# A change to a kernel

A Trainium2 kernel in raw Bass. Each change is traced through the code before it is run; then its result is given, and at the end why.

## The inputs

The reference program's inputs, by name, type and shape:

~~~text
x: float32 [8, 256, 128]
ctx_1024: float32 [8, 256, 128]
L0_attn_w_qkv: float32 [384, 128]
L0_attn_b_qkv: float32 [384]
L0_attn_w_out: float32 [128, 128]
L0_attn_b_out: float32 [128]
L0_xattn_gamma_x: float32 [128]
L0_xattn_beta_x: float32 [128]
L0_xattn_gamma_l: float32 [128]
L0_xattn_beta_l: float32 [128]
L0_xattn_Wq: float32 [128, 512]
L0_xattn_Wkv: float32 [128, 1024]
L0_xattn_Wo: float32 [512, 128]
L0_ffn_router_w: float32 [8, 128]
L0_ffn_W1: float32 [8, 128, 512]
L0_ffn_b1: float32 [8, 512]
L0_ffn_W2: float32 [8, 512, 128]
L0_ffn_b2: float32 [8, 128]
~~~

## The kernel

This version passes the check below. Parts that the changes do not touch are left out, as marked.

~~~python
import math
from contextlib import ExitStack
import numpy as np
import concourse.bass as bass
from concourse import mybir
ALU = mybir.AluOpType
ACT = mybir.ActivationFunctionType
AX = mybir.AxisListType.X
F32 = mybir.dt.float32
F16 = mybir.dt.float16
BF16 = mybir.dt.bfloat16
I32 = mybir.dt.int32
P = 128
NB, S, D = 8, 256, 128
NT = NB * S // P
NH, DH = 16, 8
XH, XD = 8, 64
INNER = XH * XD
KC = 2 * S // P
NE, FF = 8, 512
FC = FF // P
# ... lines 22 to 29 left out
def shape_constants():
    c = np.zeros((P, C_END), np.float32)
    c[:, C_ID:C_ID + P] = np.eye(P)
    half = XD // 2
# ... lines 34 to 45 left out
class Step:
    def __init__(self, t=None, r=None):
        self.t = t
        if r is None:
            self.f, self.a, self.b, self.c = t + 1, t, t - 1, t - 2
            self.F, self.A, self.B, self.C = (0 <= n < NB for n in (t + 1, t, t - 1, t - 2))
        else:
            self.f, self.a, self.b, self.c = r + 3, r + 2, r + 1, r
            self.F = self.A = self.B = self.C = True
            self.t = None
# ... lines 56 to 67 stand in the diff
        u += ["oT", "att"] * self.A + ["pT3", "o2T0", "o2T1", "xo"] * self.B
        return u
    def use(self, name):
        here = self.uses()
        at = here.index(name)
        bank = at % 2
        local = at // 2
        def rises(t):
            n = len(Step(t).uses())
            return (n + 1 - bank) // 2
        if self.t is not None:
            return bank, sum(rises(t) for t in range(-1, self.t)) + local
        before = sum(rises(t) for t in range(-1, 2))
        return bank, self.r * rises(2) + (before + local)
def each_step(engine, body):
    for t in (-1, 0, 1):
        body(Step(t))
    with engine.Fori(0, 5) as r:
        body(Step(r=r))
    for t in (7, 8, 9):
        body(Step(t))
def wait(engine, sem, value):
    if not isinstance(value, int) or value > 0:
        engine.wait_ge(sem, value)
def build(nc, x, ctx_in, wqkv, bqkv, wout, bout, gam, wq, wk, wks, wv, wo, wr, w1, b1, w2, b2, cst, sel, out):
    ctx = ExitStack()
    with ctx:
        def sb(name, shape, dt=F32):
            return ctx.enter_context(nc.sbuf_tensor(name, shape, dt))
        def pb(name, shape, dt=F32):
            return ctx.enter_context(nc.psum_tensor(name, shape, dt))
        def sem(name):
            return ctx.enter_context(nc.semaphore(name))
        xs = sb("xs", [P, NT, D])
        cx = sb("cx", [P, NT, D])
        vall = sb("vall", [P, NT, D])
        y3 = vall
        yT = cx[:, :, :].rearrange("p t d -> p (t d)")
# ... lines 106 to 110 left out
        gam_s = sb("gam_s", [P, 4])
        wq_s = sb("wq_s", [P, INNER])
        wk_s = sb("wk_s", [P, INNER])
        wks_s = sb("wks_s", [P, INNER])
        wv_s = sb("wv_s", [P, INNER])
# ... lines 116 to 132 left out
        mv2 = sb("mv2", [P, 4, 2])
        var4 = sb("var4", [P, 4])
        lv4 = sb("lv4", [P, 4])
        rs4 = sb("rs4", [P, 4])
        xn = sb("xn", [P, 2, D])
        xnT = sb("xnT", [P, S])
        qk = sb("qk", [P, 2, 2 * D])
        ss = sb("ss", [P, 2, 2, NH])
        l2 = sb("l2", [P, 2, 2, NH])
        qn = sb("qn", [P, 2, 2, D])
        sq = qn[:, :, :, :].rearrange("p k c d -> p k (c d)")
# ... lines 144 to 146 left out
        X = sb("X", [P, NH, 2, S])
        L = sb("L", [P, NH, 2, S])
        ncol = sb("ncol", [P, NH, 2])
        rcol = sb("rcol", [P, NH, 2])
        vp = sb("vp", [P, NH, 2, DH + 2])
        aoT = sb("aoT", [P, 4, S])
        den = sb("den", [P, 2, NH])
        rden = sb("rden", [P, 2, NH])
        o = sb("o", [P, 2, D])
        oT = sb("oT", [P, S])
        cn = sb("cn", [P, 2, D])
        cT = sb("cT", [P, S])
# ... lines 159 to 172 stand in the diff
        mT = sb("mT", [XH, S], BF16)
        E = sb("E", [P, 2, KC, S])
        sel_f = E[:, :, :, :].rearrange("p a b c -> p (a b c)")[0:XH, 0:XH * P]
        rpv = sb("rpv", [P, 2, 4])
        oh = sb("oh", [XD + 1, 4, S])
        o2 = sb("o2", [P, 2, INNER])
        o2T = sb("o2T", [P, 4, S])
        yn = sb("yn", [P, 2, D])
        yTs = sb("yTs", [P, S])
        Xf = X[:, :, :, :].rearrange("p a b c -> p (a b c)")
        w1_s = Xf[:, 0:NE * FF].rearrange("p (e f) -> p e f", e=NE)
        w2_s = Xf[:, NE * FF:2 * NE * FF].rearrange("p (e c d) -> p e c d", e=NE, c=FC)
# ... lines 185 to 188 left out
        G = Lf[:, 2 * NT * P:4 * NT * P].bitcast(BF16).rearrange("p (r q) -> p r q", r=4)
        o2f = o2[:, :, :].rearrange("p a b -> p (a b)")
        probs, tmp8, hot = (o2f[:, n * NT * NE:(n + 1) * NT * NE].rearrange("p (t e) -> p t e", t=NT) for n in range(3))
        hotb = o2f[:, 768:768 + NT * NE // 2].bitcast(BF16).rearrange("p (t e) -> p t e", t=NT)
        dest = o2f[:, 832:832 + NT].bitcast(I32)
        r16 = o2f[:, 848:848 + 6 * NT].rearrange("p (n t) -> p n t", n=6)
        eqd = o2f[:, 512:512 + 2 * P].rearrange("p (r q) -> p r q", r=2)
        zero = aoT[:, :, :].rearrange("p g q -> p (g q)")[:, 0:CAP]
# ... lines 197 to 204 stand in the diff
        psW = pb("psW", [P, 2, 512])
        psC = pb("psC", [P, 2, 512])
        psS = pb("psS", [P, KC, S])
        psA = pb("psA", [P, 512])
        psP = pb("psP", [P, 512])
        psAg = psA[:, :].rearrange("p (g q) -> p g q", g=2)
        psPh = psP[:, :].rearrange("p (h q) -> p h q", h=2)
        ring = [psC[:, 0, :], psC[:, 1, :], psS[:, 0:2, :].rearrange("p a b -> p (a b)"),
                psS[:, 2:4, :].rearrange("p a b -> p (a b)")]
        psR = psA[:, 0:NT * NE].rearrange("p (t e) -> p t e", t=NT)
        x_loaded, ctx_loaded, attn_w_loaded = sem("x_loaded"), sem("ctx_loaded"), sem("attn_w_loaded")
        xattn_w_loaded, exp_b_loaded, exp_w_loaded = sem("xattn_w_loaded"), sem("exp_b_loaded"), sem("exp_w_loaded")
        dve_consts = sem("dve_consts")
        x_var_ready, x_rs_ready = sem("x_var_ready"), sem("x_rs_ready")
        work_filled = [sem(f"work_filled{n}") for n in range(2)]
        work_read = [sem(f"work_read{n}") for n in range(2)]
        xn_ready, ss_ready, l2_ready, stack_ready = sem("xn_ready"), sem("ss_ready"), sem("l2_ready"), sem("stack_ready")
        cos_done, clip_done, ln_done, diff_done = sem("cos_done"), sem("clip_done"), sem("ln_done"), sem("diff_done")
        act_chain, kern_done, vp_ready, av_done = sem("act_chain"), sem("kern_done"), sem("vp_ready"), sem("av_done")
        ao_stored, o_ready, oh_stored = sem("ao_stored"), sem("o_ready"), sem("oh_stored")
# ... lines 225 to 231 stand in the diff
        zeroed, scattered = sem("zeroed"), sem("scattered")
        xin_loaded = [sem(f"xin_loaded{n}") for n in range(4)]
        xinT_filled, xinT_ready = sem("xinT_filled"), sem("xinT_ready")
        h_filled, h_stored, y_filled, y_stored = sem("h_filled"), sem("h_stored"), sem("y_filled"), sem("y_stored")
        gathered, final_ready, out_done = sem("gathered"), sem("final_ready"), sem("out_done")
        y_saved = [sem(f"y_saved{n}") for n in range(2)]
        block = ctx.enter_context(nc.Block())
        def W(s, name):
            bank, n = s.use(name)
            return bank, n, psW[:, bank, :]
        blocks = [(0, blk) for blk in range(4)] + [(e, 0) for e in range(1, NE)]
        def store_hidden(eng, m, first):
# ... lines 244 to 247 left out
            for c in range(first, FC, 2):
                eng.wait_ge(h_filled, FC * m + c + 1)
                dst, src, bias = hT[m % 2][:, c, 0:width], ring[c][:, 0:width], b1_s[:, e, c:c + 1]
                if first == 0:
                    eng.activation(dst, src, ACT.Relu, bias=bias).then_inc(h_even, 1)
                else:
                    eng.tensor_scalar(dst, src, bias, 0.0, ALU.add, ALU.max).then_inc(h_odd, 1)
        h_even, h_odd = sem("h_even"), sem("h_odd")
        ybank = [psP[:, :], psW[:, 1, :]]
        @block.sync
        def _(sp):
            sp.dma_start(xs[:, :, :], x.rearrange("(t p) d -> p t d", p=P)).then_inc(x_loaded, 16)
            for dst, src in ((cst_s, cst), (wqkv_s, wqkv), (bqkv_s, bqkv), (wout_s, wout), (bout_s, bout)):
                sp.dma_start(dst[:, :], src).then_inc(attn_w_loaded, 16)
            sp.dma_start(cx[:, :, :], ctx_in.rearrange("(t p) d -> p t d", p=P)).then_inc(ctx_loaded, 16)
            for dst, src in ((gam_s, gam), (wk_s, wk), (wks_s, wks), (wv_s, wv), (wq_s, wq), (sel_f, sel), (wr_s, wr)):
                sp.dma_start(dst if dst is sel_f else dst[:, :], src).then_inc(xattn_w_loaded, 16)
            sp.dma_start(wo_s[:, :, :], wo.rearrange("(c p) d -> p c d", p=P)).then_inc(xattn_w_loaded, 16)
            sp.dma_start(b1_s[:, :, :], b1.rearrange("p (e c) -> p e c", e=NE)).then_inc(exp_b_loaded, 16)
            sp.dma_start(b2_s[:, :], b2).then_inc(exp_b_loaded, 16)
            sp.wait_ge(dve_consts, 1)
# ... lines 269 to 290 stand in the diff
                if e > 4:
                    sp.wait_ge(xinT_filled, e - 4)
                row = (e - 1) * CAP
                sp.dma_start(xin[:, r, 0:2, :], x_slots[row:row + 2 * P, :].rearrange("(c p) d -> p c d", p=P))\
                  .then_inc(xin_loaded[r], 16)
                sp.dma_start(xin[0:CAP - 2 * P, r, 2, :], x_slots[row + 2 * P:row + CAP, :]).then_inc(xin_loaded[r], 16)
            for e in range(1, NE):
                r = e % 2
                sp.wait_ge(y_stored, 4 + e)
# ... lines 300 to 302 left out
                sp.dma_start(y_slots[row + 2 * P:row + CAP, :], yo[0:CAP - 2 * P, r, 2, :]).then_inc(y_saved[r], 16)
            out_v = out.rearrange("(t p) d -> p t d", p=P)
            for n in range(4):
                sp.wait_ge(final_ready, n + 1)
                sp.dma_start(out_v[:, 4 * n:4 * n + 4, :], xs[:, 4 * n:4 * n + 4, :]).then_inc(out_done, 16)
            sp.wait_ge(out_done, 64)
            for r in range(2):
                sp.wait_ge(y_saved[r], 32 * len(range(r or 2, NE, 2)))
            sp.wait_ge(zeroed, 16 * 7)
# ... lines 312 to 323 stand in the diff
            for t in range(NT):
                pool.indirect_dma_start(x_slots, bass.IndirectOffsetOnAxis(ap=dest[:, t:t + 1], axis=0),
                                        y3[:, t, :], None, bounds_check=SLOTS - 1, oob_is_err=False)\
                    .then_inc(scattered, 16)
            for r in range(2):
                pool.wait_ge(y_saved[r], 32 * len(range(r or 2, NE, 2)))
            pool.wait_ge(y_stored, 4)
            for t in range(NT):
                pool.indirect_dma_start(res[:, t, :], None, y_slots,
                                        bass.IndirectOffsetOnAxis(ap=dest[:, t:t + 1], axis=0),
                                        bounds_check=SLOTS - 1, oob_is_err=False).then_inc(gathered, 16)
        @block.scalar
        def _(act):
# ... lines 337 to 341 left out
            def head(s, h):
                act.wait_ge(scores_done, s.b * XH + h + 1)
                wait(act, pv_done, s.b * XH + h - 1)
                act.activation(E[:, h % 2, :, :], psS[:, :, :], ACT.Exp).then_inc(exps_done, 1)
            def store_head(s, h):
                act.wait_ge(pv_done, s.b * XH + h + 1)
                if h >= 4:
                    bank, u, _ = W(s, f"pT{h // 2 - 2}")
                    act.wait_ge(work_filled[bank], u + 1)
                act.activation(oh[:, h % 4, :], psPh[0:XD + 1, h % 2, :], ACT.Copy).then_inc(oh_stored, 1)
            def inv_std(c, var, rs, value):
                act.wait_ge(var, value)
                act.activation(lv4[:, c:c + 2], var4[:, c:c + 2], ACT.Ln)
# ... lines 355 to 367 stand in the diff
                        act.wait_ge(clip_done, s.a * 8 + 2 * g + 2)
                        act.activation(L[:, hs, :, :], X[:, hs, :, :], ACT.Ln, bias=1.0)
                        act.activation(X[:, hs, :, :], X[:, hs, :, :], ACT.Ln, bias=1.0, scale=-1.0)\
# ... lines 371 to 387 stand in the diff
                        act.wait_ge(diff_done, s.a * 4 + g + 1)
                        xg = X[:, 4 * g:4 * g + 4, :, :]
                        act.activation(xg, xg, ACT.Tanh, scale=0.25).then_inc(act_chain, 1)
                    for g in range(4):
                        act.wait_ge(act_chain, s.a * 12 + g + 1)
                        xg = X[:, 4 * g:4 * g + 4, :, :]
# ... lines 394 to 399 left out
                def kernel_value(g):
                    act.wait_ge(act_chain, s.a * 12 + 8 + g + 1)
                    xg = X[:, 4 * g:4 * g + 4, :, :]
                    act.activation(xg, xg, ACT.Exp, scale=DECAY).then_inc(kern_done, 1)
# ... lines 404 to 427 left out
        def norm_pair(dve, dst, src, mean, rs, done):
            for c in range(2):
                last = dve.tensor_scalar(dst(c), src(c), mean(c), rs(c), ALU.subtract, ALU.mult)
            last.then_inc(done, 1)
        @block.vector
        def _(dve):
            dve.memset(zero[:, :], 0.0).then_inc(dve_consts, 1)
# ... lines 435 to 450 left out
            dve.tensor_scalar(lnvar[:, :], mv[:, :, 1], LN_EPS, None, ALU.add).then_inc(x_var_ready, 1)
# ... lines 452 to 455 left out
            dve.tensor_copy(sel_s[:, :], sel_f).then_inc(dve_consts, 1)
            dve.wait_ge(x_rs_ready, 1)
            def flat(ap):
                return ap.rearrange("p a b -> p (a b)")
            def body(s):
                def filled(name):
# ... lines 462 to 467 stand in the diff
                              lambda c: lnrs[:, bass.ds(2 * s.f + c, 1)], xn_ready)
                if s.B:
# ... lines 470 to 475 stand in the diff
                if s.B:
# ... lines 477 to 548 stand in the diff
                if s.F:
                    dve.wait_ge(l2_ready, s.f + 1)
                    for kind in range(2):
                        dve.tensor_tensor(
                            qn[:, kind, :, :].rearrange("p c (h d) -> p c h d", h=NH),
                            qk[:, :, kind * D:kind * D + D].rearrange("p c (h d) -> p c h d", h=NH),
                            l2[:, :, kind, :].rearrange("p c (h a) -> p c h a", a=1).to_broadcast([P, 2, NH, DH]), ALU.mult)
                    dve.drain()
                    def twice(ap):
                        return ap.rearrange("p g (a d) -> p g a d", a=1).to_broadcast([P, 2 * NH, 2, DH])
                    for kind in range(2):
                        unit = qn[:, kind, :, :].rearrange("p c (h d) -> p (c h) d", h=NH)
                        high = stack[:, kind, :, 0:3:2, :] if kind == 0 else stack[:, kind, :, 0:2, :]
                        dve.tensor_copy(high, twice(unit))
                    dve.drain()
                    for kind in range(2):
                        unit = qn[:, kind, :, :].rearrange("p c (h d) -> p (c h) d", h=NH)
                        low = stack[:, kind, :, 1:4:2, :] if kind == 0 else stack[:, kind, :, 2:4, :]
                        last = dve.tensor_tensor(low, twice(unit), twice(stack[:, kind, :, 0, :]), ALU.subtract)
                    last.then_inc(stack_ready, 1)
                if s.B:
                    for n in range(2 * XH):
                        read, w = filled(f"mx{n}")
                        dve.tensor_reduce(out=mx[:, n % 2, n // 2:n // 2 + 1], in_=w, op=ALU.max, axis=AX).then_inc(read, 1)
                    dve.drain()
                    dve.tensor_scalar(negm[:, :, :], mx[:, :, :], -1.0, None, ALU.mult).then_inc(negm_ready, 1)
                if s.F:
                    for name, dst in (("qS", qT), ("kS", kT)):
                        read, w = filled(name)
                        dve.tensor_copy(dst[:, :, :].rearrange("p a b -> p (a b)"), w.bitcast(F16)).then_inc(read, 1)
                if s.B:
                    read, w = filled("mT")
                    dve.tensor_copy(mT[:, :], w[0:XH, :].bitcast(BF16)[:, 0:S]).then_inc(read, 1)
                def norm_heads(n):
                    read, w = filled(f"pT{n}")
                    heads = w[:, 0:4 * (XD + 1)].rearrange("p (h q d) -> p h q d", h=2, q=2)
                    dve.reciprocal(rpv[:, n % 2, :].rearrange("p (h q) -> p h q", h=2), heads[:, :, :, XD])
                    dve.drain()
                    dst = o2[:, :, 2 * n * XD:(2 * n + 2) * XD].rearrange("p q (h d) -> p h q d", h=2)
                    dve.tensor_tensor(dst, heads[:, :, :, 0:XD],
                                      rpv[:, n % 2, :].rearrange("p (h q a) -> p h q a", h=2, a=1).to_broadcast([P, 2, 2, XD]),
                                      ALU.mult).then_inc(read, 1)
                def statistics(c, sources, scale, shift, ready):
                    dve.drain()
                    for n, src in enumerate(sources):
                        dve.bn_stats(st2[:, c + n, :], src)
                    dve.drain()
                    for n in range(2):
# ... lines 597 to 616 stand in the diff
                            dve.wait_ge(cos_done, s.f * 8 + 2 * g + pair + 1)
                            dve.tensor_scalar(X[:, 4 * g + 2 * pair:4 * g + 2 * pair + 2, :, :].rearrange("p a b c -> p (a b c)"),
# ... lines 619 to 629 stand in the diff
                    norm_heads(1)
                if s.A:
                    aos = []
                    for q in range(2):
                        read, w = filled(f"ao{q}")
                        aos.append((read, w.rearrange("p (h d) -> p h d", h=NH)))
                        dve.tensor_scalar(den[:, q, :], aos[q][1][:, :, DH + 1], 1e-12, None, ALU.mult)
                    dve.drain()
                    for q in range(2):
                        dve.tensor_tensor(den[:, q, :], den[:, q, :], aos[q][1][:, :, DH], ALU.max)
# ... lines 640 to 642 left out
                    for q in range(2):
                        dve.tensor_tensor(o[:, q, :].rearrange("p (h d) -> p h d", h=NH), aos[q][1][:, :, 0:DH],
                                          rden[:, q, :].rearrange("p (h a) -> p h a", a=1).to_broadcast([P, NH, DH]),
                                          ALU.mult).then_inc(aos[q][0], 1)
# ... lines 647 to 649 left out
                if s.A:
                    read, w = filled("oT")
                    dve.tensor_copy(oT[:, :], w[:, 0:S]).then_inc(read, 1)
                    read, w = filled("att")
                    xa = xs[:, bass.ds(2 * s.a, 2), :]
                    dve.tensor_tensor(xa, xa,
                                      w[:, 0:S].rearrange("p (c d) -> p c d", c=2), ALU.add).then_inc(read, 1)
                    statistics(0, [flat(xs[:, bass.ds(2 * s.a + c, 1), :]) for c in range(2)],
                               1.0 + LN_EPS, LN_EPS * LN_EPS, x1_var_ready)
                if s.B:
                    norm_heads(3)
                    for n in range(2):
                        read, w = filled(f"o2T{n}")
                        dve.tensor_copy(o2T[:, 2 * n:2 * n + 2, :].rearrange("p a b -> p (a b)"), w).then_inc(read, 1)
                    read, w = filled("xo")
                    xo_t = xs[:, bass.ds(2 * s.b, 2), :]
                    dve.tensor_tensor(xo_t, xo_t, w[:, 0:S].rearrange("p (c d) -> p c d", c=2), ALU.add).then_inc(read, 1)
# ... lines 667 to 734 left out
            def store_inputs(m):
                e = blocks[m][0]
                dve.wait_ge(xinT_filled, e)
                if e > 2:
                    dve.wait_ge(h_filled, FC * (m - 1))
# ... lines 740 to 761 left out
            for n in range(4):
                dve.wait_ge(gathered, 16 * NT) if n == 0 else None
                dve.tensor_tensor(xs[:, 4 * n:4 * n + 4, :], xs[:, 4 * n:4 * n + 4, :],
                                  res[:, 4 * n:4 * n + 4, :], ALU.add).then_inc(final_ready, 1)
        @block.tensor
        def _(pe):
            pe.wait_ge(attn_w_loaded, 80)
            pe.wait_ge(dve_consts, 2)
            def body(s):
                def fill(name):
                    bank, u, w = W(s, name)
                    wait(pe, work_read[bank], u)
                    return work_filled[bank], w
                def stored(name):
                    bank, u, _ = W(s, name)
                    pe.wait_ge(work_read[bank], u + 1)
                def turn(name, src, ready, value):
                    pe.wait_ge(ready, value)
                    full, w = fill(name)
# ... lines 781 to 790 stand in the diff
                        if c == 0:
                            stored("xnT")
# ... lines 793 to 798 stand in the diff
                            stored("ctxT")
# ... lines 800 to 826 stand in the diff
                        mm = pe.matmul(w[:, c * NE:(c + 1) * NE], yTs[:, c * P:(c + 1) * P], wr_s[:, :],
# ... lines 828 to 838 stand in the diff
                        full, w = fill(name)
                        wv_ = w.bitcast(F16).rearrange("p (g c t) -> p g c t", g=4, c=2)
                        for g in range(4):
                            for c in range(2):
                                src = stack[:, kind, c * NH + 4 * g:c * NH + 4 * g + 4, :, :].rearrange("p h s d -> p (h s d)")
                                mm = pe.transpose(wv_[:, g, c, :], src, id16[:, :])
                        mm.then_inc(full, 1)
                if s.B:
                    pe.wait_ge(negm_ready, s.b + 1)
                    full, w = fill("mT")
                    for c in range(2):
                        mm = pe.transpose(w[0:XH, :].bitcast(BF16)[:, c * P:(c + 1) * P], negm[:, c, :], idb[:, :])
                    mm.then_inc(full, 1)
                def scores(h):
# ... lines 853 to 863 stand in the diff
                    pe.wait_ge(exps_done, s.b * XH + h + 1)
                    wait(pe, oh_stored, s.b * XH + h)
                    for c in range(KC):
                        mm = pe.matmul(psPh[0:XD + 1, h % 2, :], V[:, c, h, :], E[:, h % 2, c, :],
                                       start=(c == 0), stop=(c == KC - 1))
# ... lines 869 to 875 stand in the diff
                            mm = pe.matmul(psAg[32 * j:32 * j + DH + 2, g % 2, :], vp[:, h, c, :], X[:, h, c, :],
                                           start=(c == 0), stop=(c == 1), tile_position=(0, 32 * j))
                    mm.then_inc(av_done, 1)
                def cosines(g, pair):
                    if g == 0 and pair == 0:
                        stored("kS")
                    wait(pe, clip_done, s.f * 8 + 2 * g + pair)
                    for c in range(2):
                        for m in range(2):
                            j = 2 * pair + m
                            rows = slice(32 * j, 32 * j + 32)
                            mm = pe.matmul(psC[:, m, c * S:(c + 1) * S], kT[rows, g, c * P:(c + 1) * P], qT[rows, g, :],
# ... lines 888 to 894 stand in the diff
                    full, w = fill(f"pT{n}")
                    for m in range(2):
                        for q in range(2):
                            at = (2 * m + q) * (XD + 1)
                            mm = pe.transpose(w[:, at:at + XD + 1], oh[:, (2 * n + m) % 4, q * P:(q + 1) * P],
                                              ident[0:XD + 1, 0:XD + 1])
                    mm.then_inc(full, 1)
                for g in range(4):
                    if s.A:
# ... lines 904 to 916 left out
                if s.A:
                    pe.wait_ge(ao_stored, s.a * 4 + 4)
                    for q in range(2):
                        full, w = fill(f"ao{q}")
                        for g in range(4):
                            mm = pe.transpose(w[:, g * P:(g + 1) * P], aoT[:, g, q * P:(q + 1) * P], ident)
                        mm.then_inc(full, 1)
# ... lines 924 to 1075 left out
~~~

## The check

Each version is built for the chip and then run in the instruction-level simulator with its race detector on. The run must end, and the outputs must be finite and agree with the reference within bounds. A version can fail by a data race, a semaphore race, a deadlock, NaN or inf, wrong values, a read of memory that it has not written, or a refusal by the build. The simulator fills memory that was never written with NaN and refuses most reads of bytes that still belong to an earlier tile.

## Change 1, to the kernel above

~~~diff
--- before.py
+++ after.py
@@ -56,12 +56,9 @@
             self.r = r
     def uses(self):
         u = []
-        u += ["xnT"] * self.F + ["ctxT"] * self.B
-        u += [f"qkv{c}" for c in range(2)] * self.F
-        u += [f"kx{n}" for n in range(4)] * self.B + [f"v{n}" for n in range(2)] * self.B
-        u += ["yT"] * self.C + ["latT"] * self.B
-        u += ["v2", "v3", "q0", "q1", "kl0", "kl1"] * self.B
-        u += ["logits"] * self.C
+        u += ["latT"] * self.B + ["xnT"] * self.F + ["ctxT", "q0", "q1"] * self.B
+        u += ["qkv0", "qkv1"] * self.F + ["kl0", "kl1", "kx0", "kx1", "kx2", "kx3"] * self.B
+        u += ["yT", "logits"] * self.C
         u += [f"mx{n}" for n in range(2 * XH)] * self.B
         u += ["qS", "kS"] * self.F + ["mT"] * self.B
         u += ["pT0", "pT1"] * self.B + ["ao0", "ao1"] * self.A + ["pT2"] * self.B
@@ -159,14 +156,10 @@
         ln = sb("ln", [P, 2, D])
         lT = sb("lT", [P, S])
         kcs = sb("kcs", [P, 4, 2, S])
-        k1 = sb("k1", [P, 4, 2 * S], F16)
-        k2 = sb("k2", [P, 4, 2 * S], F16)
-        q1 = sb("q1", [P, 4, S], F16)
-        q2 = sb("q2", [P, 4, S], F16)
-        KS = sb("KS", [P, XH, 2 * S], F16)
-        QQ = sb("QQ", [P, 2, XH, S], F16)
-        Q1 = QQ[:, 0]
-        Q2 = QQ[:, 1]
+        kf = sb("kf", [P, 4, 2 * S])
+        qf = sb("qf", [P, 4, S])
+        kb = sb("kb", [P, 4, 2 * S], BF16)
+        qb = sb("qb", [P, 4, S], BF16)
         V = sb("V", [P, KC, XH, XD + 1])
         mx = sb("mx", [P, 2, XH])
         negm = sb("negm", [P, 2, XH], BF16)
@@ -197,8 +190,7 @@
         zb = sb("zb", [P, P], BF16)
         xin = E[:, :, :, :].rearrange("p a b c -> p (a b c)")[:, 0:4 * 3 * D].rearrange("p (r c d) -> p r c d", r=4, c=3)
         xinT = kcs[:, :, :, :].rearrange("p a b c -> p (a b c)")[:, 0:2 * CAP].rearrange("p (r s) -> p r s", r=2)
-        hT = [KS[:, :, :].rearrange("p a b -> p (a b)").bitcast(F32).rearrange("p (c s) -> p c s", c=FC),
-              QQ[:, :, :, :].rearrange("p k a b -> p (k a b)").bitcast(F32).rearrange("p (c s) -> p c s", c=FC)]
+        hT = [kf, sb("hT1", [P, FC, 2 * S])]
         yo = o2T[:, :, :].rearrange("p a b -> p (a b)")[:, 0:2 * 3 * D].rearrange("p (r c d) -> p r c d", r=2, c=3)
         x_slots = nc.dram_tensor("x_slots", (SLOTS, D), F32, kind="Internal").ap()
         y_slots = nc.dram_tensor("y_slots", (SLOTS, D), F32, kind="Internal").ap()
@@ -225,7 +217,8 @@
         x1_var_ready, x1_rs_ready = sem("x1_var_ready"), sem("x1_rs_ready")
         x2_var_ready, x2_rs_ready = sem("x2_var_ready"), sem("x2_rs_ready")
         cn_ready, ln_ready, yn_ready = sem("cn_ready"), sem("ln_ready"), sem("yn_ready")
-        split_ready, stacked = sem("split_ready"), sem("stacked")
+        qf_ready, kl_ready, kx_ready, kqb_ready = sem("qf_ready"), sem("kl_ready"), sem("kx_ready"), sem("kqb_ready")
+        v_filled, v_stored = sem("v_filled"), sem("v_stored")
         negm_ready, scores_done, exps_done, pv_done = sem("negm_ready"), sem("scores_done"), sem("exps_done"), sem("pv_done")
         lg_sub, lg_exp, pbc_ready, prow_filled, prow_ready = sem("lg_sub"), sem("lg_exp"), sem("pbc_ready"), sem("prow_filled"), sem("prow_ready")
         g_ready, g_used, rank_done, dest_ready = sem("g_ready"), sem("g_used"), sem("rank_done"), sem("dest_ready")
@@ -269,22 +262,9 @@
             for n in range(NE - 1):
                 rows = x_slots[n * CAP:(n + 1) * CAP, :].rearrange("a d -> (a d)").rearrange("(p f) -> p f", p=P)
                 sp.dma_start(rows, zero[:, :]).then_inc(zeroed, 16)
-            def body(s):
-                if s.t == 8:
-                    sp.wait_ge(av_done, 4 * NB)
-                    sp.dma_start(w1_s, w1.rearrange("e p f -> p e f")).then_inc(exp_w_loaded, 16)
-                    sp.dma_start(w2_s, w2.rearrange("e (c p) d -> p e c d", p=P)).then_inc(exp_w_loaded, 16)
-                if not s.B:
-                    return
-                sp.wait_ge(split_ready, s.b + 1)
-                wait(sp, scores_done, s.b * XH)
-                for dst, low, high in ((KS[:, :, :], k1, k2), (Q1, q1, q1), (Q2, q2, q2)):
-                    heads = dst.rearrange("p (c two) n -> p two c n", two=2)
-                    for two in range(2):
-                        for half, src in ((0, low), (1, high)):
-                            sp.dma_start(heads[64 * half:64 * half + 64, two], src[64 * two:64 * two + 64, :, :])\
-                              .then_inc(stacked, 16)
-            each_step(sp, body)
+            sp.wait_ge(av_done, 4 * NB)
+            sp.dma_start(w1_s, w1.rearrange("e p f -> p e f")).then_inc(exp_w_loaded, 16)
+            sp.dma_start(w2_s, w2.rearrange("e (c p) d -> p e c d", p=P)).then_inc(exp_w_loaded, 16)
             sp.wait_ge(scattered, 16 * NT)
             for e in range(1, NE):
                 r = (e - 1) % 4
@@ -312,12 +292,23 @@
         @block.gpsimd
         def _(pool):
             def body(s):
-                if not s.A:
-                    return
+                def round_heads(dst, src, ready):
+                    pool.wait_ge(dve_consts, 1)
+                    pool.wait_ge(ready, s.b + 1)
+                    pool.tensor_scalar(dst, src, 1.0, None, ALU.mult).then_inc(kqb_ready, 1)
                 for g in range(4):
-                    pool.wait_ge(ln_done, s.a * 4 + g + 1)
-                    pool.tensor_tensor(X[:, 4 * g:4 * g + 4, :, :], X[:, 4 * g:4 * g + 4, :, :],
-                                       L[:, 4 * g:4 * g + 4, :, :], ALU.subtract).then_inc(diff_done, 1)
+                    if s.A:
+                        pool.wait_ge(ln_done, s.a * 4 + g + 1)
+                        pool.tensor_tensor(X[:, 4 * g:4 * g + 4, :, :], X[:, 4 * g:4 * g + 4, :, :],
+                                           L[:, 4 * g:4 * g + 4, :, :], ALU.subtract).then_inc(diff_done, 1)
+                    if s.B and g == 0:
+                        round_heads(qb[:, :, :], qf[:, :, :], qf_ready)
+                        round_heads(kb[:, :, S:2 * S], kf[:, :, S:2 * S], kl_ready)
+                    if s.B and g == 1:
+                        pool.wait_ge(kx_ready, s.b + 1)
+                        pool.tensor_tensor(kf[:, :, 0:S], kcs[:, :, 0, :], kcs[:, :, 1, :], ALU.add)
+                        pool.drain()
+                        pool.tensor_scalar(kb[:, :, 0:S], kf[:, :, 0:S], 1.0, None, ALU.mult).then_inc(kqb_ready, 1)
             each_step(pool, body)
             pool.wait_ge(dest_ready, 1)
             pool.wait_ge(zeroed, 16 * 7)
@@ -355,13 +346,13 @@
                 act.drain()
                 act.activation(rs4[:, c:c + 2], lv4[:, c:c + 2], ACT.Exp, scale=-0.5).then_inc(rs, 1)
             def body(s):
-                def value_tile(n):
-                    bank, u, w = W(s, f"v{n}")
+                def value_tiles(n):
                     if n == 0:
                         wait(act, pv_done, s.b * XH)
-                    act.wait_ge(work_filled[bank], u + 1)
-                    act.activation(V[:, n, :, 0:XD], w.rearrange("p (h d) -> p h d", h=XH), ACT.Copy)\
-                       .then_inc(work_read[bank], 1)
+                    act.wait_ge(v_filled, 2 * s.b + n + 1)
+                    act.activation(V[:, 2 - 2 * n:4 - 2 * n, :, 0:XD],
+                                   psS[:, :, :].rearrange("p (t c) (h d) -> p t (c h) d", t=2, d=XD), ACT.Copy)\
+                       .then_inc(v_stored, 1)
                 for g in range(4):
                     if s.A:
                         hs = slice(4 * g, 4 * g + 4)
@@ -371,17 +362,13 @@
                            .then_inc(ln_done, 1)
                     if g == 0 and s.C:
                         inv_std(2, x2_var_ready, x2_rs_ready, s.c + 1)
-                    if g == 1 and s.B:
-                        value_tile(0)
-                        value_tile(1)
+                    if g < 2 and s.B:
+                        value_tiles(g)
                     if g == 1 and s.F:
                         act.wait_ge(ss_ready, s.f + 1)
                         act.activation(l2[:, :, :, :], ss[:, :, :, :], ACT.Ln)
                         act.drain()
                         act.activation(l2[:, :, :, :], l2[:, :, :, :], ACT.Exp, scale=-0.5).then_inc(l2_ready, 1)
-                    if g == 2 and s.B:
-                        value_tile(2)
-                        value_tile(3)
                 if s.A:
                     act.preload_act_table_set(TA_TABLE)
                     for g in range(4):
@@ -462,6 +449,10 @@
                     bank, u, w = W(s, name)
                     dve.wait_ge(work_filled[bank], u + 1)
                     return work_read[bank], w
+                if s.B:
+                    dve.wait_ge(x1_rs_ready, s.b + 1)
+                    norm_pair(dve, lambda c: ln[:, c, :], lambda c: flat(xs[:, bass.ds(2 * s.b + c, 1), :]),
+                              lambda c: mv2[:, c, 0:1], lambda c: rs4[:, c:c + 1], ln_ready)
                 if s.F:
                     norm_pair(dve, lambda c: xn[:, c, :], lambda c: flat(xs[:, bass.ds(2 * s.f + c, 1), :]),
                               lambda c: flat(mv[:, bass.ds(2 * s.f + c, 1), 0:1]),
@@ -470,6 +461,9 @@
                     norm_pair(dve, lambda c: cn[:, c, :], lambda c: flat(cx[:, bass.ds(2 * s.b + c, 1), :]),
                               lambda c: flat(mv[:, bass.ds(NT + 2 * s.b + c, 1), 0:1]),
                               lambda c: lnrs[:, bass.ds(NT + 2 * s.b + c, 1)], cn_ready)
+                    read, w = filled("latT")
+                    dve.tensor_scalar(lT[:, :], w[:, 0:S], gam_s[:, 2:3], gam_s[:, 3:4], ALU.mult, ALU.add)\
+                       .then_inc(read, 1)
                 if s.F:
                     read, w = filled("xnT")
                     dve.tensor_copy(xnT[:, :], w[:, 0:S]).then_inc(read, 1)
@@ -477,72 +471,45 @@
                     read, w = filled("ctxT")
                     dve.tensor_scalar(cT[:, :], w[:, 0:S], gam_s[:, 0:1], gam_s[:, 1:2], ALU.mult, ALU.add)\
                        .then_inc(read, 1)
+                    for n in range(2):
+                        read, w = filled(f"q{n}")
+                        dve.tensor_scalar(qf[:, 2 * n:2 * n + 2, :].rearrange("p a b -> p (a b)"), w,
+                                          XD ** -0.5, None, ALU.mult).then_inc(read, 1)
+                    dve.drain().then_inc(qf_ready, 1)
                 if s.F:
                     for c in range(2):
                         read, w = filled(f"qkv{c}")
                         dve.tensor_tensor(qk[:, c, :], w[:, 0:2 * D], bqkv_s[:, 0:2 * D], ALU.add)
                         dve.tensor_tensor(flat(vall[:, bass.ds(2 * s.f + c, 1), :]), w[:, 2 * D:3 * D],
                                           bqkv_s[:, 2 * D:3 * D], ALU.add).then_inc(read, 1)
-                    dve.drain()
-                    dve.tensor_tensor(sq[:, :, :], qk[:, :, :], qk[:, :, :], ALU.mult)
-                    dve.drain()
-                    dve.tensor_reduce(out=ss[:, :, :, :].rearrange("p c k h -> p (c k h)"),
-                                      in_=sq[:, :, :].rearrange("p c (g d) -> p (c g) d", d=DH), op=ALU.add, axis=AX)
-                    dve.drain()
-                    dve.tensor_scalar(ss[:, :, :, :], ss[:, :, :, :], 1e-24, None, ALU.max).then_inc(ss_ready, 1)
-                if s.B:
+                if s.B:
+                    for n in range(2):
+                        read, w = filled(f"kl{n}")
+                        dve.tensor_copy(kf[:, 2 * n:2 * n + 2, S:2 * S], w.rearrange("p (a b) -> p a b", a=2))\
+                           .then_inc(read, 1)
+                    dve.drain().then_inc(kl_ready, 1)
                     for n in range(4):
                         read, w = filled(f"kx{n}")
                         dve.tensor_tensor(kcs[:, n, :, :].rearrange("p a b -> p (a b)"), w, rope, ALU.mult)\
                            .then_inc(read, 1)
+                    dve.drain().then_inc(kx_ready, 1)
+                if s.F:
+                    dve.drain()
+                    dve.tensor_tensor(sq, qk[:, :, :], qk[:, :, :], ALU.mult)
+                    dve.drain()
+                    dve.tensor_reduce(out=ss[:, :, :, :].rearrange("p c k h -> p (c k h)"),
+                                      in_=sq.rearrange("p c (g d) -> p (c g) d", d=DH), op=ALU.add, axis=AX)
+                    dve.drain()
+                    dve.tensor_scalar(ss[:, :, :, :], ss[:, :, :, :], 1e-24, None, ALU.max).then_inc(ss_ready, 1)
                 if s.C:
                     dve.wait_ge(x2_rs_ready, s.c + 1)
-                    for c in range(2):
-                        dve.tensor_scalar(yn[:, c, :], flat(xs[:, bass.ds(2 * s.c + c, 1), :]), mv2[:, 2 + c, 0:1],
-                                          rs4[:, 2 + c:3 + c], ALU.subtract, ALU.mult)
-                    last = dve.tensor_scalar(flat(y3[:, bass.ds(2 * s.c, 1), :]), flat(xs[:, bass.ds(2 * s.c, 1), :]),
-                                             mv2[:, 2, 0:1], rs4[:, 2:3], ALU.subtract, ALU.mult)
-                    last.then_inc(yn_ready, 1)
-                    dve.tensor_scalar(flat(y3[:, bass.ds(2 * s.c + 1, 1), :]), flat(xs[:, bass.ds(2 * s.c + 1, 1), :]),
-                                      mv2[:, 3, 0:1], rs4[:, 3:4], ALU.subtract, ALU.mult)
-                if s.B:
-                    dve.wait_ge(x1_rs_ready, s.b + 1)
-                    norm_pair(dve, lambda c: ln[:, c, :], lambda c: flat(xs[:, bass.ds(2 * s.b + c, 1), :]),
-                              lambda c: mv2[:, c, 0:1], lambda c: rs4[:, c:c + 1], ln_ready)
-                if s.B:
-                    dve.drain()
-                    dve.tensor_tensor(kcs[:, :, 0, :], kcs[:, :, 0, :], kcs[:, :, 1, :], ALU.add)
-                    wait(dve, stacked, s.b * 192)
-                if s.C:
+                    norm_pair(dve, lambda c: yn[:, c, :], lambda c: flat(xs[:, bass.ds(2 * s.c + c, 1), :]),
+                              lambda c: mv2[:, 2 + c, 0:1], lambda c: rs4[:, 2 + c:3 + c], yn_ready)
+                    dve.drain()
+                    dve.tensor_copy(y3[:, bass.ds(2 * s.c, 2), :], yn[:, :, :])
                     read, w = filled("yT")
-                    dve.tensor_copy(yT[:, bass.ds(s.c * S, S)], w[:, 0:S])
-                    dve.tensor_copy(yTs[:, :], w[:, 0:S]).then_inc(read, 1)
-                if s.B:
-                    read, w = filled("latT")
-                    dve.tensor_scalar(lT[:, :], w[:, 0:S], gam_s[:, 2:3], gam_s[:, 3:4], ALU.mult, ALU.add)\
-                       .then_inc(read, 1)
-                    dve.drain()
-                    dve.tensor_copy(k1[:, :, 0:S], kcs[:, :, 0, :])
-                    dve.drain()
-                    dve.tensor_tensor(k2[:, :, 0:S], kcs[:, :, 0, :], k1[:, :, 0:S], ALU.subtract)
-                    qs = [filled(f"q{n}") for n in range(2)]
-                    for n, (read, w) in enumerate(qs):
-                        dve.tensor_scalar(q1[:, 2 * n:2 * n + 2, :].rearrange("p a b -> p (a b)"), w,
-                                          XD ** -0.5, None, ALU.mult)
-                    dve.drain()
-                    for n, (read, w) in enumerate(qs):
-                        dve.scalar_tensor_tensor(q2[:, 2 * n:2 * n + 2, :].rearrange("p a b -> p (a b)"), w,
-                                                 XD ** -0.5, q1[:, 2 * n:2 * n + 2, :].rearrange("p a b -> p (a b)"),
-                                                 ALU.mult, ALU.subtract).then_inc(read, 1)
-                    ks = [filled(f"kl{n}") for n in range(2)]
-                    for n, (read, w) in enumerate(ks):
-                        dve.tensor_copy(k1[:, 2 * n:2 * n + 2, S:2 * S], w.rearrange("p (a b) -> p a b", a=2))
-                    dve.drain()
-                    for n, (read, w) in enumerate(ks):
-                        dve.tensor_tensor(k2[:, 2 * n:2 * n + 2, S:2 * S], w.rearrange("p (a b) -> p a b", a=2),
-                                          k1[:, 2 * n:2 * n + 2, S:2 * S], ALU.subtract).then_inc(read, 1)
-                    dve.drain().then_inc(split_ready, 1)
-                if s.C:
+                    dve.tensor_copy(yTs[:, :], w[:, 0:S])
+                    dve.tensor_copy(yT[:, bass.ds(s.c * S, S)], w[:, 0:S]).then_inc(read, 1)
                     read, w = filled("logits")
                     dve.tensor_copy(lgs[:, bass.ds(2 * s.c, 2), :], w[:, 0:2 * NE].rearrange("p (c e) -> p c e", c=2))\
                        .then_inc(read, 1)
@@ -597,20 +564,29 @@
                         dve.bn_aggr(mv2[:, c + n, :], st2[:, c + n, :])
                     dve.drain()
                     dve.tensor_scalar(var4[:, c:c + 2], mv2[:, c:c + 2, 1], scale, shift, ALU.mult, ALU.add).then_inc(ready, 1)
+                def values_over_sums(g):
+                    hs = slice(4 * g, 4 * g + 4)
+                    dve.wait_ge(kern_done, s.a * 4 + g + 1)
+                    dve.tensor_reduce(out=ncol[:, hs, :], in_=X[:, hs, :, :], op=ALU.add, axis=AX)
+                    dve.drain()
+                    dve.reciprocal(rcol[:, hs, :], ncol[:, hs, :])
+                    dve.drain()
+                    for c in range(2):
+                        dve.tensor_tensor(vp[:, hs, c, 0:DH],
+                                          vall[:, bass.ds(2 * s.a + c, 1), 32 * g:32 * g + 32]
+                                          .rearrange("p a (h d) -> p (a h) d", h=4),
+                                          rcol[:, hs, c:c + 1].to_broadcast([P, 4, DH]), ALU.mult)
+                    dve.tensor_copy(vp[:, hs, :, DH], rcol[:, hs, :]).then_inc(vp_ready, 1)
+                if s.A:
+                    values_over_sums(0)
                 for g in range(4):
-                    hs = slice(4 * g, 4 * g + 4)
                     if s.A:
-                        dve.wait_ge(kern_done, s.a * 4 + g + 1)
-                        dve.tensor_reduce(out=ncol[:, hs, :], in_=X[:, hs, :, :], op=ALU.add, axis=AX)
-                        dve.drain()
-                        dve.reciprocal(rcol[:, hs, :], ncol[:, hs, :])
-                        dve.drain()
-                        for c in range(2):
-                            dve.tensor_tensor(vp[:, hs, c, 0:DH],
-                                              vall[:, bass.ds(2 * s.a + c, 1), 32 * g:32 * g + 32]
-                                              .rearrange("p a (h d) -> p (a h) d", h=4),
-                                              rcol[:, hs, c:c + 1].to_broadcast([P, 4, DH]), ALU.mult)
-                        dve.tensor_copy(vp[:, hs, :, DH], rcol[:, hs, :]).then_inc(vp_ready, 1)
+                        if g < 3:
+                            values_over_sums(g + 1)
+                        if s.t == 0 and g == 0:
+                            dve.wait_ge(zeroed, 16 * 7)
+                        dve.wait_ge(av_done, s.a * 4 + g + 1)
+                        dve.tensor_copy(aoT[:, g, :], psAg[:, g % 2, :]).then_inc(ao_stored, 1)
                     if s.F:
                         wait(dve, av_done, s.f * 4 + g - 3)
                         for pair in range(2):
@@ -619,11 +595,6 @@
                                               psC[:, :, :].rearrange("p a b -> p (a b)"),
                                               float(np.float32(-1.0 + CLIP)), float(np.float32(1.0 - CLIP)),
                                               ALU.max, ALU.min).then_inc(clip_done, 1)
-                    if s.A:
-                        if s.t == 0 and g == 0:
-                            dve.wait_ge(zeroed, 16 * 7)
-                        dve.wait_ge(av_done, s.a * 4 + g + 1)
-                        dve.tensor_copy(aoT[:, g, :], psAg[:, g % 2, :]).then_inc(ao_stored, 1)
                     if s.B and g == 2:
                         norm_heads(0)
                 if s.B:
@@ -781,10 +752,32 @@
                     for c in range(2):
                         mm = pe.transpose(w[:, c * P:(c + 1) * P], src[:, c, :], ident)
                     mm.then_inc(full, 1)
+                def values(n, src):
+                    if n == 0:
+                        wait(pe, exps_done, s.b * XH)
+                    else:
+                        pe.wait_ge(v_stored, 2 * s.b + 1)
+                    for c in range(2):
+                        mm = pe.matmul(psS[:, 2 * c:2 * c + 2, :].rearrange("p a b -> p (a b)"),
+                                       src[:, c * P:(c + 1) * P], wv_s[:, :], start=True, stop=True)
+                    mm.then_inc(v_filled, 1)
+                if s.B:
+                    turn("latT", ln, ln_ready, s.b + 1)
                 if s.F:
                     turn("xnT", xn, xn_ready, s.f + 1)
                 if s.B:
                     turn("ctxT", cn, cn_ready, s.b + 1)
+                def keys_or_queries(name, weights):
+                    for n in range(2):
+                        full, w = fill(f"{name}{n}")
+                        for m in range(2):
+                            c = 2 * n + m
+                            mm = pe.matmul(w[:, m * S:(m + 1) * S], weights[:, c * P:(c + 1) * P], lT[:, :],
+                                           start=True, stop=True)
+                        mm.then_inc(full, 1)
+                if s.B:
+                    stored("latT")
+                    keys_or_queries("q", wq_s)
                 if s.F:
                     for c in range(2):
                         full, w = fill(f"qkv{c}")
@@ -793,6 +786,8 @@
                         pe.matmul(w[:, 0:3 * D], xnT[:, c * P:(c + 1) * P], wqkv_s[:, :], start=True, stop=True)\
                           .then_inc(full, 1)
                 if s.B:
+                    keys_or_queries("kl", wk_s)
+                    values(0, lT)
                     for n in range(4):
                         full, w = fill(f"kx{n}")
                         if n == 0:
@@ -800,27 +795,8 @@
                         pe.matmul(w[:, 0:S], wk_s[:, n * P:(n + 1) * P], cT[:, :], start=True, stop=True)
                         pe.matmul(w[:, S:2 * S], wks_s[:, n * P:(n + 1) * P], cT[:, :], start=True, stop=True)\
                           .then_inc(full, 1)
-                    for n in range(2):
-                        full, w = fill(f"v{n}")
-                        pe.matmul(w, cT[:, n * P:(n + 1) * P], wv_s[:, :], start=True, stop=True).then_inc(full, 1)
                 if s.C:
                     turn("yT", yn, yn_ready, s.c + 1)
-                if s.B:
-                    turn("latT", ln, ln_ready, s.b + 1)
-                    for n in range(2):
-                        full, w = fill(f"v{2 + n}")
-                        if n == 0:
-                            stored("latT")
-                        pe.matmul(w, lT[:, n * P:(n + 1) * P], wv_s[:, :], start=True, stop=True).then_inc(full, 1)
-                    for name, weights in (("q", wq_s), ("kl", wk_s)):
-                        for n in range(2):
-                            full, w = fill(f"{name}{n}")
-                            for m in range(2):
-                                c = 2 * n + m
-                                mm = pe.matmul(w[:, m * S:(m + 1) * S], weights[:, c * P:(c + 1) * P], lT[:, :],
-                                               start=True, stop=True)
-                            mm.then_inc(full, 1)
-                if s.C:
                     full, w = fill("logits")
                     stored("yT")
                     for c in range(2):
@@ -828,11 +804,15 @@
                                        start=True, stop=True)
                     mm.then_inc(full, 1)
                 if s.B:
-                    pe.wait_ge(stacked, (s.b + 1) * 192)
+                    values(1, cT)
+                if s.B:
+                    pe.wait_ge(kqb_ready, 3 * s.b + 3)
                     for n in range(2 * XH):
                         h, c = n // 2, n % 2
+                        rows = slice(XD * (h % 2), XD * (h % 2) + XD)
                         full, w = fill(f"mx{n}")
-                        pe.matmul(w, Q1[:, h, c * P:(c + 1) * P], KS[:, h, :], start=True, stop=True).then_inc(full, 1)
+                        pe.matmul(w, qb[rows, h // 2, c * P:(c + 1) * P], kb[rows, h // 2, :], start=True, stop=True)\
+                          .then_inc(full, 1)
                 if s.F:
                     pe.wait_ge(stack_ready, s.f + 1)
                     for kind, name in enumerate(("qS", "kS")):
@@ -853,11 +833,10 @@
                     wait(pe, exps_done, s.b * XH + h)
                     if h == 0:
                         stored("mT")
+                    rows = slice(XD * (h % 2), XD * (h % 2) + XD)
                     for c in range(KC):
                         dst = psS[:, c, :]
-                        keys = KS[:, h, c * P:(c + 1) * P]
-                        pe.matmul(dst, keys, Q1[:, h, :], start=True, stop=False)
-                        pe.matmul(dst, keys, Q2[:, h, :], start=False, stop=False)
+                        pe.matmul(dst, kf[rows, h // 2, c * P:(c + 1) * P], qf[rows, h // 2, :], start=True, stop=False)
                         mm = pe.matmul(dst, sel_s[:, h * P:(h + 1) * P], mT[:, :], start=False, stop=True)
                     mm.then_inc(scores_done, 1)
                 def weighted(h):
@@ -869,7 +848,7 @@
                     mm.then_inc(pv_done, 1)
                 def attention(g):
                     pe.wait_ge(vp_ready, s.a * 4 + g + 1)
-                    wait(pe, ao_stored, s.a * 4 + g - 1)
+                    wait(pe, ao_stored, s.a * 4 + g)
                     for c in range(2):
                         for j in range(4):
                             h = 4 * g + j
@@ -888,7 +867,7 @@
                                            start=True, stop=True)
                     mm.then_inc(cos_done, 1)
                 if s.B:
-                    stored("v3")
+                    pe.wait_ge(v_stored, 2 * s.b + 2)
                     scores(0)
                 def turn_heads(n):
                     pe.wait_ge(oh_stored, s.b * XH + 2 * n + 2)
~~~

### Trace

1. Hunks in order.
- `uses()`: the psW ring is reordered; v0..v3 go.
- SBUF: k1, k2, q1, q2, KS, QQ go; kf, qf (F32), kb, qb (BF16) come.
- `hT`: now kf and a new hT1.
- Semaphores: split_ready, stacked out; qf_ready, kl_ready, kx_ready, kqb_ready, v_filled, v_stored in.
- SP: stacking DMAs go; weight loads follow av_done directly.
- Pool: rounds qf and kf, adds the two halves of kcs.
- ACT: `value_tiles` reads psS, writes two V tiles at a time.
- DVE: ln norm first, copies into qf and kf, yn then y3, `values_over_sums(g+1)` ahead of the psA copy.
- PE: new order, values into psS, 64-row matmuls for mx and scores, ao_stored wait raised by one.

2. Does the ring order agree on all sides? A middle step lists latT, xnT, ctxT, q0, q1, qkv0, qkv1, kl0, kl1, kx0..3, yT, logits, mx. PE turns latT, xnT, ctxT, then q, qkv, kl, kx, yT, logits, mx. DVE reads latT, xnT, ctxT, q, qkv, kl, kx, yT, logits. All three agree. At t=-1 the list is xnT, qkv0, qkv1, qS, kS; at t=9 it is yT, logits. `rises` recomputes both counts from `len(Step(t).uses())`.

3. Space: removed per partition 4+4+2+2+8+8 = 28 KiB; added kf 8, qf 4, kb 4, qb 2, hT1 8 = 26 KiB. PSUM stays 4+4+4+2+2 = 16 KiB. hT[0] is [P,4,512], hT1 [P,FC,512], as before.

4. Values. `psS[:, 2*c:2*c+2, :]` is 512 fp32, one bank per matmul. ACT views psS as [P,2,8,64] and writes `V[:, 2 - 2 * n:4 - 2 * n, :, 0:64]`, also [P,2,8,64]: n=0 (lT) goes to tiles 2,3, n=1 (cT) to 0,1, where v2,v3 and v0,v1 went. For b=0: `v_filled` reaches 1, ACT stores, `v_stored` 1 admits `values(1, cT)`, ACT waits 2, and `pe.wait_ge(v_stored, 2 * s.b + 2)` holds scores(0). For b=1 `wait(pe, exps_done, 8)` protects the last exp's read. V's old readers are covered by `wait(act, pv_done, s.b * XH)`. Closed.

5. Can these waits cycle? ACT at g=0 serves ln, then inv_std for C, then value_tiles(0). PE reaches `values(0, lT)` after kl, needing only DVE copies. Logits need DVE's yn, which needs x2_rs_ready from ACT g=0. ACT's value_tiles(1) needs PE past logits; DVE takes yT and logits before `dve.wait_ge(l2_ready, s.f + 1)`. No cycle appears.

6. Pool. For b=0 three increments occur: qb, high kb, low kb; `pe.wait_ge(kqb_ready, 3 * s.b + 3)` asks 3, for b=7 24. The low kf half is written by `tensor_tensor`, followed by `pool.drain()` and the incremented rounding, so PE's fp32 read is ordered too. Pool's g=1 needs ln_done of group 1, which ACT issues after value_tiles(0); PE has then not yet needed kqb_ready. All operands are SBUF, so the ban on GpSimd touching PSUM is respected.

7. What did the removed `stacked` and `split_ready` waits protect? For b=1, DVE rewrites qf after `filled("q0")`; that fill follows every earlier score matmul on PE, and the Trainium skill's tensor engine page says MATMULs complete in program order. kf's high half follows kl0 likewise. Pool rewrites kf's low half after kx_ready, itself behind kx fills. DVE rewrites kcs after PE passed kqb_ready 3, hence after Pool's read. lT and cT are rewritten behind later turns on PE.

8. Head layout: the old copy put source rows 64·two of chunk c in head 2c+two. The new `rows` is 64·(h%2) in chunk h//2: the same. qf carries `XD ** -0.5`. mx now comes from bf16 values, but the same bf16 -max enters every score of a row and cancels on normalisation by V's extra column.

9. Row tiles: mx n and n+2 share a bank, with `work_read` between, so head 0 at rows 0..63 and head 1 at rows 64..127 do not overlap. In scores, odd h writes `psS[:, c, :]` from rows 64..127, then `sel_s[:, ...]` with mT, 8 rows from partition 0, accumulates in the same bank with no wait. Could the two overlap as row tiles? The PSUM page warns that different row tiles may not access one bank at once, measured for tiles of one tiling mode. Here one operand spans 64 rows and the other 8, so the modes may differ; the skill does not say what happens then. The printed lines give no tile position. On the queue the writes land in issue order. The overlap of the row tiles stays an open risk, on hardware more clearly than as a conflict between engines.

10. DVE lookahead. psA is one bank, two halves. `vp_ready` for g+1 now precedes the copy of g, so the old g-1 bound would let PE write the bank during the read; `wait(pe, ao_stored, s.a * 4 + g)` closes that. For a=0, DVE does sums 0 and 1, waits av_done 1, copies; PE attention(1) waits ao_stored 1. Clip of group g follows av_done for that group, so X is free. Does kern_done for g+1 always arrive before clip g is needed? ACT's order of `kernel_value` and heads is in left-out lines, so this cannot be settled from print.

11. ln early: x1_rs_ready for b comes from statistics of the step before; mv2[0:2] and rs4[0:2] are rewritten only later by statistics(0). yn has a drain before the y3 copy. y3 tile c overlays vall tile c, last read when a=c, two steps earlier. yT columns of c overlay cx tiles already normalised when b=c.

12. SP: `sp.wait_ge(av_done, 4 * NB)` is 32, the last attention read of X; w1 and w2 fill 8192 elements, X's size. hT[0] over kf is written only after expert fills on PE, past every score.

13. Weighing: no certain fault follows. The riskiest new access is the psS sharing between values and scores, closed by `pe.wait_ge(v_stored, 2 * s.b + 2)`. Residual risks are the odd-head row tiles (a bank conflict) and the unseen ACT order (a hang). The forecast is a pass.

Verdict before the run: it passes the check (chance of passing: 68 in 100).

### Result

The version passed the check.

## Why change 1 passed

A near version failed with a data race:

~~~text
PsumBankConflict: PSUM bank conflict (core 0): PE WRITE(psA) and the earlier DVE READ(psA) both use PSUM bank 6, partitions 0-31, and nothing orders them: the earlier instruction is DVE instruction #916 and engine PE is only synchronized with DVE instructions through #915.
Prior Instruction I-1984 : DVE TensorCopy wait:S[av_done]>=29 out=[dt.float32@aoT_set:[[1024, 128], [1, 256]]] in=[dt.float32@psA_set:[[512, 128], [1, 256]]]  update:S[ao_stored]++1
[cut]
~~~

From that version to this one:

~~~diff
--- before.py
+++ after.py
@@ -849,5 +849,5 @@
                 def attention(g):
                     pe.wait_ge(vp_ready, s.a * 4 + g + 1)
-                    wait(pe, ao_stored, s.a * 4 + g - 1)
+                    wait(pe, ao_stored, s.a * 4 + g)
                     for c in range(2):
                         for j in range(4):
~~~

The weakest place is PSUM bank `psA`. Its two halves alternate by `g % 2`, and DVE now calls `values_over_sums(g + 1)` before it copies group g. `vp_ready` therefore no longer shows that the copy before it is done. `wait(pe, ao_stored, s.a * 4 + g)` keeps this right.

The near version had `s.a * 4 + g - 1`, and its message fits exactly. The DVE copy waits `av_done` >= 29 = 4·7 + 0 + 1, so a = 7, g = 0. PE's `attention(1)` would wait `vp_ready` 30 and `ao_stored` 28. DVE raises `vp_ready` to 30 just before that copy (#916), so PE is ordered only through #915. With the new bound PE waits `ao_stored` 29, raised by the copy itself.

Before change 1 the g-1 bound sufficed: DVE issued the `vp_ready` increment for g+1 after the copy of g, so that wait covered the copy.

Step t = 7 is the first A step with F false. Earlier steps were likely shielded by the `clip_done` waits in `cosines`; the PE order there is left out.

The rule, that two engines may not use one bank on the same partitions unordered, is in the message and the skill's PSUM page, which gives bank × quadrant.

The trace in hindsight. The forecast was right. Step 10 decided it: "the old g-1 bound would let PE write the bank during the read" is the near version's failure. Step 13 ranked `psS` sharing as riskiest.

False steps: step 5, "needing only DVE copies": `latT` needs `ln_ready`, behind ACT's `x1_rs_ready`, and `values(0, lT)` also waits `exps_done` 8·b. Step 11, "rewritten only later by statistics(0)": that writes `mv2` and `var4`; ACT's `inv_std` writes `rs4`. Neither moves the verdict.

Steps 10 and 12 partly rest on left-out ACT and PE lines. The pass settles step 10's hang doubt for this run; step 9's row tiles on the chip stay open.

To carry over. When a producer is moved ahead of a copy out of PSUM on the same engine, check which waits used that producer's semaphore as proof of the copy, and recount the explicit wait on the copy for every group, including steps where other work drops out.
